# Node MLP: early prefetch of single-edge rows on GpSimd, and the edge-joining arithmetic split from the feature build on VectorE; later trips for the edge-block steps in `edge_chains`

A Trainium2 kernel in raw Bass, reviewed for correctness before it was run.

## The reference

~~~python
import numpy as np
import jax
import jax.numpy as jnp
def _softmax(x, axis=-1):
    return jax.nn.softmax(x, axis=axis)
def _gelu(x):
    return jax.nn.gelu(x, approximate=True)
def _silu(x):
    return jax.nn.silu(x)
def _sigmoid(x):
    return jax.nn.sigmoid(x)
def _layernorm(x, axis=-1, eps=1e-05):
    m = jnp.mean(x, axis=axis, keepdims=True)
    v = jnp.var(x, axis=axis, keepdims=True)
    return (x - m) / jnp.sqrt(v + eps)
def _scatter_add(tgt, idx, src, axis=0):
    return tgt.at[idx].add(src)
def _segment_sum(src, seg, n):
    return jax.ops.segment_sum(src, seg, n)
kernel_name = 'mk_gnn_preln_d2_gnn_r8_5284cc'
def setup_inputs(seed: int=0):
    np.random.seed(seed)
    _w = jnp.asarray
    def _rec_inputs():
        import jax
        import jax.numpy as jnp
        _gk = jax.random.key(seed)
        x = -0.0003713 + 1 * jax.random.normal(jax.random.fold_in(_gk, 1), (12500, 256), jnp.float32)
        src = jax.random.randint(jax.random.fold_in(_gk, 2), (200000,), 0, 12500, jnp.int32)
        dst = jnp.minimum((12500 * jax.random.uniform(jax.random.fold_in(_gk, 3), (200000,)) ** 2.0).astype(jnp.int32), 99999)
        _o = jnp.argsort(dst, stable=True)
        src = src[_o]
        dst = dst[_o]
        edge_attr_96 = -4.21973e-05 + 0.999841 * jax.random.normal(jax.random.fold_in(_gk, 12), (200000, 96), jnp.float32)
        return (x, src, dst, edge_attr_96)
    x, src, dst, edge_attr_96 = _rec_inputs()
    def _L0_gnn_setup():
        import jax, jax.numpy as jnp
        import numpy as np
        N_NODES = 6250
        N_EDGES = 100000
        EDGE_F = 96
        NODE_F = 256
        GLOB_F = 64
        HIDDEN = 1024
        N_GRAPHS = 8
        MLP_IN = NODE_F + 3 * EDGE_F + GLOB_F
        key = jax.random.key(seed)
        ks = jax.random.split(key, 9)
        x = jax.random.normal(ks[0], (N_NODES, NODE_F), dtype=jnp.float32)
        edge_attr = jax.random.normal(ks[1], (N_EDGES, EDGE_F), dtype=jnp.float32)
        u = jax.random.normal(ks[2], (N_GRAPHS, GLOB_F), dtype=jnp.float32)
        W1 = jax.random.normal(ks[3], (MLP_IN, HIDDEN), dtype=jnp.float32) * (1.0 / np.sqrt(MLP_IN))
        b1 = jax.random.normal(ks[4], (HIDDEN,), dtype=jnp.float32) * 0.01
        W2 = jax.random.normal(ks[5], (HIDDEN, NODE_F), dtype=jnp.float32) * (1.0 / np.sqrt(HIDDEN))
        b2 = jax.random.normal(ks[6], (NODE_F,), dtype=jnp.float32) * 0.01
        edge_index = jax.random.randint(ks[7], (2, N_EDGES), 0, N_NODES, dtype=jnp.int64 if jax.config.jax_enable_x64 else jnp.int32)
        batch = jnp.sort(jax.random.randint(ks[8], (N_NODES,), 0, N_GRAPHS, dtype=jnp.int32))
        return {'x': x, 'edge_attr': edge_attr, 'u': u, 'W1': W1, 'b1': b1, 'W2': W2, 'b2': b2, 'edge_index': edge_index, 'batch': batch}
    _L0_gnn_all = _L0_gnn_setup()
    _L0_gnn_in = {k: v for k, v in _L0_gnn_all.items() if k in ('u', 'W1', 'b1', 'W2', 'b2')}
    del _L0_gnn_all
    def _L1_gnn_setup():
        import jax, jax.numpy as jnp
        import numpy as np
        N = 6250
        E = 100000
        IN = 256
        HID = 64
        HEADS = 4
        OUT = 256
        NEG_SLOPE = 0.2
        def _gat_layer(x, src, dst, W, a_src, a_dst, b, heads, concat):
            n = x.shape[0]
            h = (x @ W).reshape(n, heads, -1)
            al_s = jnp.einsum('nhf,hf->nh', h, a_src)
            al_d = jnp.einsum('nhf,hf->nh', h, a_dst)
            e = jax.nn.leaky_relu(al_s[src] + al_d[dst], NEG_SLOPE)
            m = jax.lax.stop_gradient(jax.ops.segment_max(e, dst, num_segments=n))
            ex = jnp.exp(e - m[dst])
            denom = jax.ops.segment_sum(ex, dst, num_segments=n)
            alpha = ex / (denom[dst] + 1e-16)
            out = jax.ops.segment_sum(h[src] * alpha[:, :, None], dst, num_segments=n)
            out = out.reshape(n, -1) if concat else out.mean(axis=1)
            return out + b
        key = jax.random.key(seed)
        ks = jax.random.split(key, 12)
        s = 0.1
        return {'x': jax.random.normal(ks[0], (N, IN), jnp.float32), 'edge_index': jax.random.randint(ks[1], (2, E), 0, N, dtype=jnp.int32), 'W1': jax.random.normal(ks[2], (IN, HEADS * HID), jnp.float32) * s, 'att_src1': jax.random.normal(ks[3], (HEADS, HID), jnp.float32) * s, 'att_dst1': jax.random.normal(ks[4], (HEADS, HID), jnp.float32) * s, 'b1': jnp.zeros((HEADS * HID,), jnp.float32), 'W2': jax.random.normal(ks[5], (HEADS * HID, OUT), jnp.float32) * s, 'att_src2': jax.random.normal(ks[6], (1, OUT), jnp.float32) * s, 'att_dst2': jax.random.normal(ks[7], (1, OUT), jnp.float32) * s, 'b2': jnp.zeros((OUT,), jnp.float32)}
    _L1_gnn_all = _L1_gnn_setup()
    _L1_gnn_in = {k: v for k, v in _L1_gnn_all.items() if k in ('W1', 'att_src1', 'att_dst1', 'b1', 'W2', 'att_src2', 'att_dst2', 'b2')}
    del _L1_gnn_all
    return {'x': x, 'src': src, 'dst': dst, 'edge_attr_96': edge_attr_96, 'L0_gnn_u': _L0_gnn_in['u'], 'L0_gnn_W1': _L0_gnn_in['W1'], 'L0_gnn_b1': _L0_gnn_in['b1'], 'L0_gnn_W2': _L0_gnn_in['W2'], 'L0_gnn_b2': _L0_gnn_in['b2'], 'L1_gnn_W1': _L1_gnn_in['W1'], 'L1_gnn_att_src1': _L1_gnn_in['att_src1'], 'L1_gnn_att_dst1': _L1_gnn_in['att_dst1'], 'L1_gnn_b1': _L1_gnn_in['b1'], 'L1_gnn_W2': _L1_gnn_in['W2'], 'L1_gnn_att_src2': _L1_gnn_in['att_src2'], 'L1_gnn_att_dst2': _L1_gnn_in['att_dst2'], 'L1_gnn_b2': _L1_gnn_in['b2']}
def reference(x, src, dst, edge_attr_96, L0_gnn_u, L0_gnn_W1, L0_gnn_b1, L0_gnn_W2, L0_gnn_b2, L1_gnn_W1, L1_gnn_att_src1, L1_gnn_att_dst1, L1_gnn_b1, L1_gnn_W2, L1_gnn_att_src2, L1_gnn_att_dst2, L1_gnn_b2):
    import jax
    import jax.numpy as jnp
    def _L0_gnn_ref(x, edge_attr, u, W1, b1, W2, b2, edge_index, batch):
        import jax, jax.numpy as jnp
        import numpy as np
        N_NODES = 6250
        N_EDGES = 100000
        EDGE_F = 96
        NODE_F = 256
        GLOB_F = 64
        HIDDEN = 1024
        N_GRAPHS = 8
        MLP_IN = NODE_F + 3 * EDGE_F + GLOB_F
        col = edge_index[1]
        n = x.shape[0]
        out1 = jax.ops.segment_sum(edge_attr, col, num_segments=n)
        cnt = jax.ops.segment_sum(jnp.ones((edge_attr.shape[0], 1), edge_attr.dtype), col, num_segments=n)
        out2 = jax.ops.segment_max(edge_attr, col, num_segments=n)
        out2 = jnp.where(cnt > 0, out2, jnp.zeros_like(out2))
        out3 = out1 / jnp.maximum(cnt, 1.0)
        h = jnp.concatenate([x, out1, out2, out3, u[batch]], axis=1)
        h = jax.nn.relu(h @ W1 + b1) @ W2 + b2
        return h + x
    def _L1_gnn_ref(x, edge_index, W1, att_src1, att_dst1, b1, W2, att_src2, att_dst2, b2):
        import jax, jax.numpy as jnp
        import numpy as np
        N = 6250
        E = 100000
        IN = 256
        HID = 64
        HEADS = 4
        OUT = 256
        NEG_SLOPE = 0.2
        def _gat_layer(x, src, dst, W, a_src, a_dst, b, heads, concat):
            n = x.shape[0]
            h = (x @ W).reshape(n, heads, -1)
            al_s = jnp.einsum('nhf,hf->nh', h, a_src)
            al_d = jnp.einsum('nhf,hf->nh', h, a_dst)
            e = jax.nn.leaky_relu(al_s[src] + al_d[dst], NEG_SLOPE)
            m = jax.lax.stop_gradient(jax.ops.segment_max(e, dst, num_segments=n))
            ex = jnp.exp(e - m[dst])
            denom = jax.ops.segment_sum(ex, dst, num_segments=n)
            alpha = ex / (denom[dst] + 1e-16)
            out = jax.ops.segment_sum(h[src] * alpha[:, :, None], dst, num_segments=n)
            out = out.reshape(n, -1) if concat else out.mean(axis=1)
            return out + b
        n = x.shape[0]
        loop = jnp.arange(n, dtype=edge_index.dtype)
        ei = jnp.concatenate([edge_index, jnp.stack([loop, loop])], axis=1)
        src, dst = (ei[0], ei[1])
        h = _gat_layer(x, src, dst, W1, att_src1, att_dst1, b1, HEADS, True)
        h = jax.nn.elu(h)
        out = _gat_layer(h, src, dst, W2, att_src2, att_dst2, b2, 1, False)
        return out
    edge_index = jnp.stack([src, dst])
    batch0 = jnp.zeros((12500,), jnp.int32)
    h = jnp.maximum(_layernorm(x, axis=-1), 0.0)
    x = x + _L0_gnn_ref(h, edge_attr_96, L0_gnn_u, L0_gnn_W1, L0_gnn_b1, L0_gnn_W2, L0_gnn_b2, edge_index, batch0)
    h = jnp.maximum(_layernorm(x, axis=-1), 0.0)
    x = x + _L1_gnn_ref(h, edge_index, L1_gnn_W1, L1_gnn_att_src1, L1_gnn_att_dst1, L1_gnn_b1, L1_gnn_W2, L1_gnn_att_src2, L1_gnn_att_dst2, L1_gnn_b2)
    return x
_drawn_inputs = setup_inputs
def setup_inputs(seed=0):
    import zlib
    import numpy as np
    out = dict(_drawn_inputs(seed))
    spreads = {'L1_gnn_b1': (0.0, 0.1), 'L1_gnn_b2': (0.0, 0.1)}
    factors = {'L0_gnn_b1': 8.0, 'L0_gnn_b2': 8.0, 'L1_gnn_att_dst1': 3.874, 'L1_gnn_att_dst2': 5.247}
    for name, (base, spread) in spreads.items():
        noise = np.random.default_rng([zlib.crc32(name.encode()), seed]).standard_normal(out[name].shape)
        drawn = base * np.exp(spread * noise) if base else spread * noise
        out[name] = jnp.asarray(drawn.astype(out[name].dtype))
    for name, factor in factors.items():
        out[name] = (out[name] * factor).astype(out[name].dtype)
    return out
~~~

## The kernel before

This version passed the check below.

Parts that the change does not touch are left out, as marked.

~~~python
import numpy as np
from contextlib import ExitStack, contextmanager
import concourse.bass as bass
from concourse import mybir
F32 = mybir.dt.float32
BF16 = mybir.dt.bfloat16
I32 = mybir.dt.int32
ALU = mybir.AluOpType
ACT = mybir.ActivationFunctionType
AX = mybir.AxisListType
P = 128
XF = 256
EF = 96
BIG = 1e30
LN_EPS = 1e-5
PAD_NODE = 1 << 20
TB = 26
SLOTS = TB + 1
RECW = 3 * 4 * SLOTS + 1
TABW = 5 * P
ROWI = -(-TB // 16) * 16
class Shapes:
# ... lines 23 to 33 left out
def stage(nc, tag):
    used = []
    def sem(name):
        used.append(nc.alloc_semaphore(f"{tag}_{name}"))
# ... lines 38 to 49 left out
def item_lists(s, keep):
    width = s.KT * P
    return {name: keep["lists"][:, i * width:(i + 1) * width].rearrange("p (k e) -> p k e", e=P)
            for i, name in enumerate(("D", "Nx", "S"))}
def node_tiles(nc, eng, tiles, at, first, last):
    return nc.values_load_multi_w_load_instructions(
        tiles[0:1, at.par, first:last], engines=(eng.engine,), min_val=0, max_val=at.last,
        skip_runtime_bounds_check_because="an item's node tile is a count of tiles begun, NT at most")[1]
class Batch:
    def __init__(self, n, s):
        self.n, self.s = n, s
        self.par, self.fills = n % 2, n // 2
        self.last = s.NT - 1
    def plus(self, d):
        return Batch(self.n + d, self.s)
def over_batches(eng, s, step):
    for n in range(-1, s.NB):
        step(Batch(n, s), first=n < 0, chain=n + 1 < s.NB, ahead=n + 2 < s.NB, after=n + 3 < s.NB)
def attention(nc, s, H, keep, dr, table, acc, adt):
    NT, NI, NB = s.NT, s.NI, s.NB
    W = XF + 2 * H
    HT = H * TB
    D = XF // H
    QT = 8
    CHUNKS = [range(q, min(q + QT, TB)) for q in range(0, TB, QT)]
    NQ = len(CHUNKS)
    HEAD = 4
    EARLY = 12
    DG = EARLY // 4
    with stage(nc, f"attention{H}") as (c, sem):
        sb = lambda n, sh, dt=F32: c.enter_context(nc.sbuf_tensor(f"{n}{H}", sh, dt))
# ... lines 81 to 97 left out
        R = sb("R_", [1, H, SLOTS])
        Q = arow
# ... lines 100 to 105 left out
        pQ = c.enter_context(nc.psum_tensor(f"pQ{H}", [P, QT, P], F32))
        pA = c.enter_context(nc.psum_tensor(f"pA{H}", [P, 512], F32))
        pS = c.enter_context(nc.psum_tensor(f"pS{H}", [P, 512], F32))
        pG = [c.enter_context(nc.psum_tensor(f"pG{i}{H}", [P, 512], F32)) for i in range(4)]
# ... lines 110 to 136 left out
        PAIRS = TB // 2
        AG = (TB - EARLY) // 2
# ... lines 139 to 141 left out
        def _(sp):
            def load_drow(at):
                sp.dma_start(drow[0:5, at.par, :, :], dr["drow"][:, at.n * TB:(at.n + 1) * TB, :]).then_inc(drow_in[at.par], 16)
            def load_nodes(at):
                sp.dma_start(onehotT[:, :, :].rearrange("p k e -> p (k e)"),
                             dr["drow"][2:3, at.n * TB:(at.n + 1) * TB, :].rearrange("o k e -> o (k e)")
                             .to_broadcast([P, TB * P])).then_inc(nodes_in, 16)
            def load_tab(at):
                sp.dma_start(tabr[:, :],
                             dr["tab"][at.n * TB:(at.n + 1) * TB, :].unsqueeze(0)
                             .to_broadcast([H, TB, TABW])).then_inc(tabs_in, 16)
                sp.dma_start(recr[:, :], dr["rec"][at.n:at.n + 1, :]).then_inc(tabs_in, 16)
            def load_idx(at):
                sp.dma_start(idx[:, at.par, :], dr["src"][:, at.n * TB:(at.n + 1) * TB]).then_inc(idx_in[at.par], 16)
            def load_jpe(at):
                sp.dma_start(jrow_pe[:, at.par, 0:TB], dr["jrow"][:, at.n * TB:(at.n + 1) * TB]).then_inc(jpe_in[at.par], 16)
            def load_jv(at):
                sp.dma_start(jrow_v[:, at.par, 0:TB], dr["jrow"][:, at.n * TB:(at.n + 1) * TB]).then_inc(jv_in[at.par], 16)
            def step(b, first=False, chain=True, ahead=True, after=True):
                n, m, o = b.plus(1), b.plus(2), b.plus(3)
                if ahead:
# ... lines 163 to 191 left out
        def _(g):
            def gather(at, first=False):
                g.wait_ge(idx_in[at.par], at.fills * 16 + 16)
                for k in range(TB):
# ... lines 196 to 204 left out
        def _(pe):
            def spans(at, q, first=False):
                if q == 0:
                    pe.wait_ge(drow_in[at.par], at.fills * 16 + 16)
# ... lines 209 to 224 left out
            def aggregate(at, ks):
                for k in ks:
# ... lines 227 to 236 left out
                    if k % 2:
                        mm.then_inc(aggregated, 1)
            def step(b, first=False, chain=True, ahead=True, after=True):
                n, m = b.plus(1), b.plus(2)
                part = lambda i, j: aggregate(b, range(i, j)) if not first else None
# ... lines 242 to 287 left out
        def _(a):
# ... lines 289 to 293 left out
            def weigh(at, ks):
                for k in ks:
# ... lines 296 to 298 left out
                    if k % 2:
                        ins.then_inc(weighed_act, 1)
            def step(b, first=False, chain=True, ahead=True, after=True):
                n, m = b.plus(1), b.plus(2)
                if not chain:
# ... lines 304 to 325 left out
        def _(v):
            OPS = 12
# ... lines 328 to 340 left out
            def scores(at):
# ... lines 342 to 346 left out
                v.scalar_tensor_tensor(out=z[:, :, :], in0=zv, scalar=0.2, in1=zv,
                                       op0=ALU.mult, op1=ALU.max).then_inc(z_ready, 1)
            def local_maxima(at):
                done = linked(at.n)
# ... lines 351 to 355 left out
                v.tensor_tensor_scan(loc[:, ::-1], tab[:, 1, ::-1], fwd[:, ::-1], -BIG,
                                     ALU.add, ALU.max).then_inc(loc_ready, 1)
            def carries(at):
                n, par = at.n, at.par
# ... lines 360 to 366 left out
                v.tensor_tensor_scan(row(R[:, :, :]), row(recs[:, 0, :, :]), row(lrow[:, :, :]), -BIG,
                                     ALU.add, ALU.max).then_inc(vec, 1)
                done(v.tensor_tensor_scan(row(Q[:, :, :])[:, ::-1], row(recs[:, 1, :, :])[:, ::-1],
                                          row(arow[:, :, :])[:, ::-1], -BIG, ALU.add, ALU.max), 8)
# ... lines 371 to 376 left out
                done(v.tensor_tensor(mf[:, :].unsqueeze(2), lrow[:, :, 0:1], mf[:, :].unsqueeze(2), ALU.subtract), 12)
                v.tensor_scalar(fa[:, :], mf[:, :], 0.0, None, ALU.min).then_inc(cd_ready, 1)
            def maxima(at):
                n, par = at.n, at.par
                v.wait_ge(cols_ready, n * 2 + 2)
                v.scalar_tensor_tensor(out=m1[:, :], in0=tab[:, 2, :], scalar=psC[:, 0:1], in1=loc[:, :],
                                       op0=ALU.add, op1=ALU.max).then_inc(grown, 1)
                v.wait_ge(grown, n * 2 + 1)
                v.scalar_tensor_tensor(out=mx[:, :], in0=tab[:, 3, :], scalar=psC[:, 1:2], in1=m1[:, :],
                                       op0=ALU.add, op1=ALU.max).then_inc(grown, 1)
                v.wait_ge(grown, n * 2 + 2)
                v.tensor_tensor(zm[:, :], zt, mx[:, :], ALU.subtract).then_inc(zm_ready, 1)
# ... lines 389 to 399 left out
            def rescale(at, tile):
# ... lines 401 to 405 left out
                to = acc[:, bass.ds(tile, 1), XF:XF + H].rearrange("p o h -> p (o h)")
                v.tensor_tensor(to, to, scale[:, at.par, :], ALU.mult).then_inc(rescaled, 1)
                v.wait_ge(rescaled, at.n * 2 + 2)
            def add(at, tile, k):
# ... lines 410 to 413 left out
                to = acc[:, bass.ds(tile, 1), 0:W].rearrange("p o w -> p (o w)")
                v.tensor_tensor(to, to, pG[(k + 2 * at.par) % 4][:, 0:W], ALU.add).then_inc(added, 1)
            tiles = {}
            def step(b, first=False, chain=True, ahead=True, after=True):
                n = b.plus(1)
                def sums(i, j):
# ... lines 420 to 465 left out
class At:
    def __init__(self, turn, k, per=2):
# ... lines 468 to 471 left out
        self.half = turn + k // per
    def plus(self, d):
        return At(self.turn, self.k + d, self.per)
def steps(eng, first, loop_first, loop_end, end, step, per=2):
    for n in range(first, loop_first):
        step(At(0, n, per), n)
# ... lines 478 to 484 left out
def edge_chains(nc, s, io, dr, keep):
    NT, NP, NI, KT, ET = s.NT, s.NP, s.NI, s.KT, s.ET
    JB = 14
    NBL = NT // JB
    COUNTS = 3
    EW = s.EP // P
    G = next(g for g in range(16, 0, -1) if EW % g == 0)
    GB = G // 2
    BW = EW // 2
    BLOCKS = s.EP // 2
    NS = s.NT // 2
    HID = io["w1"].shape[1]
    HC = HID // P
    GF = io["u"].shape[1]
    N2 = 2 * P
    XB = 3
    NG = EW // G
    BUFS = 3
    with stage(nc, "edge_chains") as (c, sem):
        sb = lambda n, sh, dt=F32: c.enter_context(nc.sbuf_tensor(n, sh, dt))
# ... lines 505 to 535 left out
        pU = [c.enter_context(nc.psum_tensor(f"pU{i}", [P, 512], F32)) for i in range(3)]
# ... lines 537 to 586 left out
        pT = c.enter_context(nc.psum_tensor("pT_pre", [P, 2, N2], F32))
        pH = [c.enter_context(nc.psum_tensor(f"pH{i}", [P, 512], F32)) for i in range(4)]
# ... lines 589 to 603 left out
        nodes_ready, counted_act, full_ready = sem("nodes_ready"), sem("counted_act"), sem("full_ready")
        rows_in = [sem("rows_in0"), sem("rows_in1")]
        rows_used, parts, vec_s = sem("rows_used"), sem("parts"), sem("vec_s")
        end_ready, end_turned, nodes_turned = sem("end_ready"), sem("end_turned"), sem("nodes_turned")
        shifted, begun_ready, item_sums = sem("shifted"), sem("begun_ready"), sem("item_sums")
        jcol_ready, jcol_turned, icol_ready = sem("jcol_ready"), sem("jcol_turned"), sem("icol_ready")
        block = c.enter_context(nc.Block())
        LAST = (NG - 1) % BUFS
        eav = io["ea"].rearrange("(p e) f -> p e f", p=P)
        runv = dr["rows"][0:BLOCKS, :].rearrange("(p b) f -> p b f", p=P)
        xv = io["x"].rearrange("(s t p) f -> s p t f", p=P, t=2)
        PAIR = max(1, NG // NS)
        SPREADS = [(c0, min(512, ET - c0)) for c0 in range(0, ET, 512)]
        def counted_by(b):
            return -(-JB * (b + 1) // COUNTS) - 1
        FULL_AT = {PAIR * counted_by(b) + 5: b for b in range(NBL)}
        EDGES_AT = {g + 5: b for g, b in FULL_AT.items()}
        END_AT = max(EDGES_AT)
        TURN_AT = -(-END_AT // PAIR)
        NODES_AT, BEGUN_AT, ITEMS_AT, ROW_AT = END_AT + 4, END_AT + 7, END_AT + 10, END_AT + 13
        BLOCKS_AT = ITEMS_AT + 1
        HEADS_AT = ROW_AT + 3
        assert HEADS_AT < NG and PAIR == 2 and EW <= ET and G % 2 == 0
        @block.sync
        def _(sp):
            sp.dma_start(nat[:, :], io["dst"].rearrange("(p e) -> p e", p=P)).then_inc(nat_in, 16)
            sp.dma_start(nat_prev[:, :], io["dst_prev"].rearrange("(p e) -> p e", p=P)).then_inc(nat_in, 16)
            def load(g):
                sp.dma_start(ea[:, g % BUFS, :, :], eav[:, g * G:(g + 1) * G, :]).then_inc(ea_in[g % BUFS], 16)
            def load_x(n):
                sp.dma_start(x[:, n % XB, :, :], xv[n, :, :, :]).then_inc(x_in[n % XB], 16)
            for g in range(BUFS):
                load(g)
            sp.dma_start(w1h[:, :, :], io["w1"][0:XF, :].rearrange("(k p) n -> p k n", p=P)).then_inc(w_in, 16)
            sp.dma_start(w1u[:, :], io["w1"][XF + 3 * EF:XF + 3 * EF + GF, :]).then_inc(w_in, 16)
            sp.dma_start(b1[:, :], io["b1"].rearrange("(k p) -> p k", p=P), allow_slow_non_contiguous=True).then_inc(w_in, 16)
            sp.dma_start(u0[:, :], io["u"][0:1, :].rearrange("o f -> f o"), allow_slow_non_contiguous=True).then_inc(w_in, 16)
# ... lines 641 to 744 left out
        def _(g):
# ... lines 746 to 760 left out
            for b in range(NBL):
# ... lines 762 to 764 left out
                for q in range(JB):
# ... lines 766 to 768 left out
                    ).then_inc(rows_in[b % 2], 16)
            g.wait_ge(rows_used, NBL)
            g.wait_ge(icol_ready, 1)
            for name, of in (("D", "dst"), ("Nx", "dst_next"), ("S", "src")):
# ... lines 773 to 782 left out
            g.indirect_dma_start(out=fix[:, :, :].rearrange("p m f -> p (m f)"), out_offset=None, in_=dr["rows"],
                                 in_offset=bass.IndirectOffsetOnAxis(ap=head_i[:, 0:1], axis=0)).then_inc(fix_in, 16)
            g.wait_ge(fixed, 2)
            g.indirect_dma_start(out=dr["rows"], out_offset=bass.IndirectOffsetOnAxis(ap=head_i[:, 0:1], axis=0),
                                 in_=fix[:, :, :].rearrange("p m f -> p (m f)"), in_offset=None).then_inc(keep["fix_out"], 16)
        @block.tensor
        def _(pe):
# ... lines 790 to 796 left out
            for i, (c0, w) in enumerate(SPREADS):
                if i >= 2:
                    pe.wait_ge(spread_copied, i - 1)
                pe.matmul(pU[i % 2][:, 0:w], ones[:, :], last_f[:, c0:c0 + w], start=True, stop=True).then_inc(spread, 1)
            def items(n):
                if n == TURN_AT:
                    pe.wait_ge(end_ready, 1)
# ... lines 804 to 854 left out
        def _(v):
# ... lines 856 to 905 left out
            def begun_tiles():
# ... lines 907 to 915 left out
                v.sem_inc(begun_ready, 1)
            def items():
                v.wait_ge(item_sums, 1)
                done(v.tensor_scalar(jcol[:, :], pU[0][:, 256:256 + KT], -1.0, None, ALU.add))
# ... lines 920 to 1035 left out
            v.tensor_tensor_scan(carryT[:, 1, 1:P + 1], flagT[:, 1, :], endT[:, 1, :], carryT[:, 1, 0:1],
                                 ALU.add, ALU.max).then_inc(carried, 1)
            v.wait_ge(back, 1)
            v.tensor_copy(carry[:, :, :], pC[:, :, :]).then_inc(masked, 1)
# ... lines 1040 to 1043 left out
            v.scalar_tensor_tensor(out=fix[:, 1, :], in0=carry[:, 1, :], scalar=cut[:, 0:1], in1=fix[:, 1, :],
                                   op0=ALU.add, op1=ALU.max).then_inc(fixed, 1)
            v.wait_ge(fixed, 2)
def project_attention(v, chain, weights, att, tmp, H):
# ... lines 1048 to 1052 left out
def node_mlp(nc, s, io, dr, keep):
    NT, NS = s.NT, s.NT // 2
    HID = io["w1"].shape[1]
    HC = HID // P
    H = 4
    WG = XF + 2 * H
    N2 = 2 * P
    KK = HC // 2
    R = 3 * EF - 2 * P
    NI, KT, NB = s.NI, s.KT, s.NB
    LISTS = [(q, k0, min(4, KT - k0)) for q in range(2) for k0 in range(0, KT, 4)]
    TURN_LISTS = {3 + i: i for i in range(len(LISTS))}
    TURN_ENDS = 13
    turned_by = lambda n: sum(m <= n for m in (*TURN_LISTS, TURN_ENDS))
    with stage(nc, "node_mlp") as (c, sem):
        sb = lambda n, sh, dt=F32: c.enter_context(nc.sbuf_tensor(n, sh, dt))
        pb = lambda n: c.enter_context(nc.psum_tensor(n, [P, 512], F32))
# ... lines 1070 to 1149 left out
        LOOP = 19
        LOOP_END = LOOP + max(0, (NS - 2 - LOOP) // 2) * 2
# ... lines 1152 to 1154 left out
        tile2 = lambda view, n: view[bass.ds(n, 1), :, :, :].rearrange("o p t f -> (o p) t f")
        def all_steps(eng, step, first=-1):
            steps(eng, first, LOOP, LOOP_END, NS + 1, step)
        @block.sync
        def _(sp):
# ... lines 1160 to 1163 left out
            def step(at, n):
                if n is None or n + 2 < NS:
# ... lines 1166 to 1168 left out
                    if n is None or n + 2 >= 1:
                        sp.dma_start(x[:, nxt.par, :, :], tile2(xv, nxt.n)).then_inc(x_in[nxt.par], 16)
                        if n is None or n + 2 >= 2:
                            sp.wait_ge(m1_added, at.n * KK + (KK + 2))
                        sp.dma_start(pre[:, nxt.par, :, :], tile2(dr["pre"], nxt.n)).then_inc(pre_in[nxt.par], 16)
                prev = at.plus(-1)
                if n is None or n >= 1:
# ... lines 1176 to 1203 left out
                    sp.dma_start(dr["rec"], rec[:, :]).then_inc(lists_out, 16)
            sp.dma_start(x[:, 0, :, :], tile2(xv, 0)).then_inc(x_in[0], 16)
            sp.dma_start(pre[:, 0, :, :], tile2(dr["pre"], 0)).then_inc(pre_in[0], 16)
            sp.dma_start(b2[:, :], io["b2"].unsqueeze(0).to_broadcast([P, XF])).then_inc(b2_in, 16)
            sp.dma_start(w2[:, :, :], io["w2"].rearrange("(k p) n -> p k n", p=P)).then_inc(w2_in, 16)
            all_steps(sp, step)
            sp.wait_ge(lists_out, 16 * 9)
            sp.wait_ge(wg2_ready, 1)
            sp.dma_start(dr["wg2"], wg2[:, :, :]).then_inc(late_in, 16)
            sp.wait_ge(late_in, 16 * 4)
            for q in (x1_out, g_out):
                sp.wait_ge(q[0], 16 * ((NS + 1) // 2))
                sp.wait_ge(q[1], 16 * (NS // 2))
        @block.gpsimd
        def _(g):
            def step(at, n):
                if n is not None and n >= NS:
                    return
                if n is None or n >= 2:
                    g.wait_ge(feat_ready, at.n - 1)
                g.tensor_copy(idx[:, at.par, :, :], keep["gather"][:, :, bass.ds(at.n * 2, 2)]).then_inc(idx_ready, 1)
                g.wait_ge(idx_ready, at.n + 1)
                g.sem_inc(passed, 1)
                for t in range(2):
                    g.indirect_dma_start(
                        out=agg[:, at.par, t, :], out_offset=None, in_=dr["rows"],
                        in_offset=bass.IndirectOffsetOnAxis(ap=idx[:, at.par, 0, t:t + 1], axis=0),
                    ).then_inc(agg_in[at.par], 16)
                    for i in range(2):
                        g.indirect_dma_start(
                            out=lone_ea[:, at.par, t, i, :], out_offset=None, in_=io["ea"],
                            in_offset=bass.IndirectOffsetOnAxis(ap=idx[:, at.par, 1 + i, t:t + 1], axis=0),
                        ).then_inc(agg_in[at.par], 16)
            g.wait_ge(keep["fix_out"], 16)
            all_steps(g, step, first=0)
        @block.tensor
        def _(pe):
            pe.wait_ge(w1_in, 16 * 5)
            def turn_lists(nxt, n):
                pF = pF0[:, :].rearrange("p (k e) -> p k e", e=P)
                if n in TURN_LISTS:
                    q, k0, w = LISTS[TURN_LISTS[n]]
                    pe.wait_ge((isl_ready, srcf_ready)[q], 1)
                    pe.wait_ge(t_copied, nxt.n + 2)
                    for k in range(k0, k0 + w):
                        mm = pe.transpose(pF[:, k - k0, :], (isl, srcf)[q][:, k, :], keep["ident"][:, :])
                    mm.then_inc(list_turned, 1)
                if n == TURN_ENDS:
                    pe.wait_ge(ends_ready, 1)
                    pe.wait_ge(t_copied, nxt.n + 2)
                    for m in range(3):
                        pe.transpose(pF[0:KT, m, :], lasts[:, m, :], keep["ident"][:, :])
# ... lines 1256 to 1263 left out
            def step(at, n):
# ... lines 1265 to 1286 left out
                if n is None or n + 1 < NS:
                    pe.wait_ge(feat_ready, nxt.n + 1)
                    if n is not None and n - 1 in (*TURN_LISTS, TURN_ENDS):
                        pe.wait_ge(list_copied, turned_by(n - 1))
# ... lines 1291 to 1325 left out
        def _(a):
# ... lines 1327 to 1357 left out
            for m, name in enumerate(("g1_src", "g1_dst")):
                a.dma_start(att[:, m, :], io[name].rearrange("h d -> (h d)").unsqueeze(0)
                            .to_broadcast([P, XF])).then_inc(wg_in, 16)
            a.dma_start(g2b[:, :], io["g2_b"].unsqueeze(0).to_broadcast([P, XF])).then_inc(g2b_in, 16)
            a.dma_start(wg2[:, :, 0:XF], io["g2_w"].rearrange("(k p) n -> p k n", p=P)).then_inc(late_in, 16)
            for m, name in enumerate(("g2_src", "g2_dst")):
                a.dma_start(att2[:, m, :], io[name].rearrange("h d -> (h d)").unsqueeze(0)
                            .to_broadcast([P, XF])).then_inc(late_in, 16)
            all_steps(a, step)
        @block.vector
        def _(v):
# ... lines 1369 to 1373 left out
            def statistics(at, w, src):
# ... lines 1375 to 1381 left out
                v.wait_ge(stats[w], base + 4)
                v.tensor_scalar(var[:, w, :].unsqueeze(2), mv[:, w, :, 1:2], LN_EPS, None, ALU.add).then_inc(var_ready[w], 1)
            def inverse(at, w):
                v.wait_ge(root_ready[w], at.n + 1)
                v.reciprocal(rstd[:, w, :], root[:, w, :]).then_inc(stats[w], 1)
                v.wait_ge(stats[w], at.n * 5 + 5)
                v.scalar_tensor_tensor(out=nb[:, w, :].unsqueeze(2), in0=mv[:, w, :, 0:1], scalar=-1.0,
                                       in1=rstd[:, w, :].unsqueeze(2), op0=ALU.mult, op1=ALU.mult).then_inc(nb_ready[w], 1)
            def result(at, n):
                v.wait_ge(m2_ready, at.n + 1)
                v.tensor_tensor(x1[:, at.par, :, :], res[:, at.par, :, :],
                                pM2[:, :].rearrange("p (t f) -> p t f", t=2), ALU.add).then_inc(x1_ready, 1)
                v.wait_ge(x1_ready, at.n + 2)
                statistics(at, 1, x1[:, at.par, :, :])
            def biased(at, n):
                if n == 0:
                    v.wait_ge(g2b_in, 16)
                if n is None or n >= 2:
                    v.wait_ge(x1_out[at.par], at.half * 16)
                v.tensor_tensor(x1b[:, at.par, :, :], x1[:, at.par, :, :],
                                g2b[:, :].unsqueeze(1).to_broadcast([P, 2, XF]), ALU.add).then_inc(x1b_ready, 1)
            def features(at):
                v.wait_ge(agg_in[at.par], at.half * 96 + 96)
                lone = lambda i, j: keep["lone"][:, i, bass.ds(j, 1)]
                for t in range(2):
                    j = at.n * 2 + t
                    for m, (op0, op1) in enumerate(((ALU.mult, ALU.add), (ALU.add, ALU.max))):
                        v.scalar_tensor_tensor(out=mid[:, 0, t, m, :], in0=lone_ea[:, at.par, t, 0, :], scalar=lone(2 * m, j),
                                               in1=agg[:, at.par, t, m * EF:(m + 1) * EF], op0=op0, op1=op1).then_inc(mids, 1)
                for t in range(2):
                    j = at.n * 2 + t
                    for m, (op0, op1) in enumerate(((ALU.mult, ALU.add), (ALU.add, ALU.max))):
                        v.wait_ge(mids, at.n * 8 + (2 * t + m + 1))
                        to = feat[:, at.par, t, 0:EF] if m == 0 else mid[:, 1, t, 1, :]
                        v.scalar_tensor_tensor(out=to, in0=lone_ea[:, at.par, t, 1, :], scalar=lone(2 * m + 1, j),
                                               in1=mid[:, 0, t, m, :], op0=op0, op1=op1).then_inc(mids, 1)
                for t in range(2):
                    j = at.n * 2 + t
                    v.wait_ge(mids, at.n * 8 + (2 * t + 6))
                    v.tensor_scalar(feat[:, at.par, t, EF:2 * EF], mid[:, 1, t, 1, :],
                                    has[:, bass.ds(j, 1)], None, ALU.mult)
                    v.tensor_scalar(feat[:, at.par, t, 2 * EF:2 * P], feat[:, at.par, t, 0:EF - R],
                                    inv[:, bass.ds(j, 1)], None, ALU.mult)
                    ins = v.tensor_scalar(feat[:, at.par, t, 2 * P:3 * P].rearrange("p (g r) -> p g r", g=4),
                                          feat[:, at.par, t, EF - R:EF].unsqueeze(1).to_broadcast([P, 4, R]),
                                          inv[:, bass.ds(j, 1)], None, ALU.mult)
                ins.then_inc(feat_ready, 1)
            def add_first(at, kk):
                if kk == 0:
                    v.wait_ge(pre_in[at.par], at.half * 16 + 16)
                v.wait_ge(m1_ready, at.n * KK + (kk + 1))
                v.tensor_tensor(hid[:, at.par, 2 * kk:2 * kk + 2, :].rearrange("p k n -> p (k n)"), pM1[kk][:, :],
                                pre[:, at.par, 2 * kk:2 * kk + 2, :].rearrange("p k n -> p (k n)"), ALU.add).then_inc(m1_added, 1)
            def residual(at):
                v.wait_ge(h_ready, at.n * 2 + 2)
                v.tensor_tensor(res[:, at.par, :, :], x[:, at.par, :, :], hrow[:, at.par, :, :], ALU.add).then_inc(summed, 1)
                v.wait_ge(summed, at.n + 1)
                v.tensor_tensor(res[:, at.par, :, :], res[:, at.par, :, :],
                                b2[:, :].unsqueeze(1).to_broadcast([P, 2, XF]), ALU.add).then_inc(res_ready, 1)
            done = Chain(v, vec_i)
            def item_part(n):
# ... lines 1443 to 1522 left out
            def step(at, n):
                nxt, prev = at.plus(1), at.plus(-1)
                back = n is None or n >= 1
                front = n is None or n + 1 < NS
                mlp = n is None or 0 <= n < NS
                if back:
                    result(prev, None if n is None else n - 1)
                if mlp:
                    add_first(at, 0)
                if front:
                    v.wait_ge(x_in[nxt.par], nxt.half * 16 + 16)
                    statistics(nxt, 0, x[:, nxt.par, :, :])
                if back:
                    inverse(prev, 1)
                if mlp:
                    add_first(at, 1)
                if front:
                    inverse(nxt, 0)
                    features(nxt)
                if mlp:
                    add_first(at, 2)
                if back:
                    v.wait_ge(gt_ready, prev.n + 1)
                    v.tensor_copy(h1T[:, :, :].rearrange("p i n -> p (i n)"), pG[:, :]).then_inc(gt_copied, 1)
                if mlp:
                    add_first(at, 3)
                if front:
                    v.wait_ge(t_ready, nxt.n + 1)
                    v.tensor_copy(fT[:, nxt.par, 0:2, :].rearrange("p i n -> p (i n)"), pF0[:, :])
                    v.wait_ge(rest_ready, nxt.n + 1)
                    v.tensor_copy(fT[:, nxt.par, 2, :], pF1[:, 0:N2]).then_inc(t_copied, 1)
                if back:
                    for t in range(2):
                        v.wait_ge(go_ready, prev.n * 2 + (t + 1))
                        if t == 0 and (n is None or n >= 3):
                            v.wait_ge(g_out[prev.par], prev.half * 16)
                        v.tensor_copy(keep["ald"][:, bass.ds(prev.n * 2 + t, 1), :].rearrange("p o h -> p (o h)"),
                                      pGo[:, XF + H:WG])
                        v.tensor_copy(keep["als"][:, bass.ds(prev.n * 2 + t, 1), :].rearrange("p o h -> p (o h)"),
                                      pGo[:, XF:XF + H])
                        v.tensor_copy(grow[:, prev.par, t, :], pGo[:, 0:XF + H]).then_inc(go_copied, 1)
                        if n is not None and t == 0:
                            item_part(n)
                            lists_copied(n)
                if back:
                    biased(prev, None if n is None else n - 1)
                if front:
                    if n == -1:
                        v.wait_ge(b2_in, 16)
                    residual(nxt)
                if n == 0:
                    v.wait_ge(wg_in, 16 * 3)
                    project_attention(v, chain, wg, att, tmp, H)
                    v.sem_inc(projected, 1)
                if n == 16:
                    v.wait_ge(late_in, 16 * 3)
                    project_attention(v, chain, wg2, att2, tmp, 1)
# ... lines 1580 to 1606 left out
def close_first(nc, s, H, io, dr, keep, acc):
    NT, NS = s.NT, s.NT // 2
    D = XF // H
    WG = XF + 2
    N2 = 2 * P
    BUFS = 4
    with stage(nc, "close_first") as (c, sem):
        sb = lambda n, sh, dt=F32: c.enter_context(nc.sbuf_tensor(f"{n}_c1", sh, dt))
        pb = lambda n: c.enter_context(nc.psum_tensor(f"{n}_c1", [P, 512], F32))
# ... lines 1616 to 1630 left out
        pO = [c.enter_context(nc.psum_tensor(f"pO{i}_c1", [P, 2, 512], F32)) for i in range(2)]
# ... lines 1632 to 1638 left out
        LOOP = BUFS + 4
        LOOP_END = LOOP + max(0, (NS - BUFS - LOOP) // BUFS) * BUFS
        END = NS + 2
# ... lines 1642 to 1665 left out
        def _(g):
            def step(at, n):
                if n is not None and n >= NS:
                    return
                g.wait_ge(own_in[at.slot], at.half * 16 + 16)
                if n is None or n >= 2:
                    g.wait_ge(y_ready, at.n - 1)
                g.tensor_tensor(own[:, at.par, :, :].rearrange("p t (h d) -> p (t h) d", h=H),
                                hrow[:, at.slot, :, :].rearrange("p t (h d) -> p (t h) d", h=H),
                                two(gb, at.n).rearrange("p t h -> p (t h)").unsqueeze(2)
                                .to_broadcast([P, 2 * H, D]), ALU.mult).then_inc(own_ready, 1)
            g.wait_ge(e_ready, 2)
            steps(g, 0, LOOP, LOOP_END, END, step, BUFS)
# ... lines 1679 to 1704 left out
        def _(a):
# ... lines 1706 to 1708 left out
            def step(at, n):
# ... lines 1710 to 1720 left out
                if n is None or n >= 2:
                    prev = at.plus(-2)
                    a.wait_ge(o_ready, prev.n + 1)
                    if n is None or n - 2 >= BUFS:
                        a.wait_ge(out_done[prev.slot], prev.half * 16)
                    a.activation(two(keep["als"], prev.n)[:, :, 0:1], pO[prev.par][:, :, XF:XF + 1], ACT.Copy)
                    a.activation(two(keep["ald"], prev.n)[:, :, 0:1], pO[prev.par][:, :, XF + 1:XF + 2], ACT.Copy)
# ... lines 1728 to 1731 left out
        def _(v):
# ... lines 1733 to 1738 left out
            def scaled(at, n):
                if n is None or n >= 2:
                    v.wait_ge(y_ready, at.n - 1)
                v.tensor_tensor(t1[:, at.par, :, :].rearrange("p t (h d) -> p t h d", h=H),
                                two(acc, at.n)[:, :, 0:XF].rearrange("p t (h d) -> p t h d", h=H),
                                two(ga, at.n).unsqueeze(3).to_broadcast([P, 2, H, D]), ALU.mult).then_inc(summed, 1)
            def joined(at):
                v.wait_ge(summed, at.n + 1)
                v.wait_ge(own_ready, at.n + 1)
                v.tensor_tensor(y[:, at.par, :, :], t1[:, at.par, :, :], own[:, at.par, :, :], ALU.add).then_inc(y_ready, 1)
            def lowered(at):
                v.wait_ge(w_ready, at.n + 1)
                v.tensor_scalar(mn[:, :, :], w[:, at.par, :, :], 0.0, None, ALU.min).then_inc(mn_ready, 1)
            def elu(at, n):
                v.wait_ge(ex_ready, at.n + 1)
                if n is None or n >= 2:
                    v.wait_ge(o_ready, at.n - 1)
                v.scalar_tensor_tensor(out=h2T[:, at.par, :, :], in0=ex[:, :, :], scalar=-1.0, in1=w[:, at.par, :, :],
                                       op0=ALU.add, op1=ALU.max).then_inc(h2_ready, 1)
            def step(at, n):
                now = n is None or n < NS
# ... lines 1760 to 1770 left out
def close_last(nc, s, H, io, dr, keep, acc):
    NT, NS = s.NT, s.NT // 2
    BUFS = 6
    with stage(nc, "close_last") as (c, sem):
        sb = lambda n, sh, dt=F32: c.enter_context(nc.sbuf_tensor(f"{n}_c2", sh, dt))
# ... lines 1776 to 1786 left out
        LOOP = BUFS
        LOOP_END = LOOP + max(0, (NS - BUFS - LOOP) // BUFS) * BUFS
# ... lines 1789 to 1813 left out
        def _(v):
# ... lines 1815 to 1819 left out
            def step(at, n):
                v.wait_ge(own_in[at.slot], at.half * 32 + 32)
                tile = lambda ap, u: ap[:, bass.ds(at.n * 2 + u, 1), :].rearrange("p o f -> p (o f)")
                for u in range(2):
                    v.scalar_tensor_tensor(out=t1[:, at.par, u, :], in0=tile(acc, u)[:, 0:XF], scalar=tile(ga, u),
                                           in1=xrow[:, at.slot, u, :], op0=ALU.mult, op1=ALU.add).then_inc(summed, 1)
                if n is None or n >= BUFS:
                    v.wait_ge(out_done[at.slot], at.half * 16)
                for u in range(2):
                    v.wait_ge(summed, at.n * 2 + (u + 1))
# ... lines 1830 to 1832 left out
def setup(nc, s, keep):
    with stage(nc, "setup") as (c, sem):
        diag = c.enter_context(nc.sbuf_tensor("diag", [P, P], I32))
        cols = c.enter_context(nc.sbuf_tensor("cols", [P, P], I32))
# ... lines 1837 to 1850 left out
def gnn_layer_then_gat(nc, s, io):
    H1, H2 = io["g1_src"].shape[0], io["g2_src"].shape[0]
    dram = lambda n, sh, dt=F32: nc.dram_tensor(n, sh, dt).ap()
# ... lines 1854 to 1856 left out
    with ExitStack() as c:
        sb = lambda n, sh, dt=F32: c.enter_context(nc.sbuf_tensor(n, sh, dt))
        keep = dict(ident=sb("k_ident", [P, P]), iota=sb("k_iota", [P, P], BF16), ones=sb("k_ones", [P, 16]),
# ... lines 1860 to 1863 left out
                    items_in=c.enter_context(nc.semaphore("items_in")),
                    fix_out=c.enter_context(nc.semaphore("fix_out")))
        setup(nc, s, keep)
        with ExitStack() as c2:
            keep["lists"] = c2.enter_context(nc.sbuf_tensor("k_lists", [P, 3 * s.KT * P], I32))
            keep["jT"] = c2.enter_context(nc.sbuf_tensor("k_jT", [s.KT, P], I32))
            keep["gather"] = c2.enter_context(nc.sbuf_tensor("k_gather", [P, 3, s.NT], I32))
            keep["lone"] = c2.enter_context(nc.sbuf_tensor("k_lone", [P, 4, s.NT], F32))
# ... lines 1872 to 1874 left out
        for layer, H in ((1, H1), (2, H2)):
            with ExitStack() as c3:
                adt = c3.enter_context(nc.sbuf_tensor(f"adt{layer}", [P, s.NT, 3, H], BF16))
                attention(nc, s, H, keep, dr, dr[f"table{layer}"], acc, adt)
            (close_first if layer == 1 else close_last)(nc, s, H, io, dr, keep, acc)
_NAMES = dict(L0_gnn_u="u", L0_gnn_W1="w1", L0_gnn_b1="b1", L0_gnn_W2="w2", L0_gnn_b2="b2",
              L1_gnn_W1="g1_w", L1_gnn_att_src1="g1_src", L1_gnn_att_dst1="g1_dst", L1_gnn_b1="g1_b",
              L1_gnn_W2="g2_w", L1_gnn_att_src2="g2_src", L1_gnn_att_dst2="g2_dst", L1_gnn_b2="g2_b")
def kernel(**inputs):
# ... lines 1884 to 1899 left out
    io = {n: nc.dram_tensor(f"in_{n}", a.shape, mybir.dt.from_np(a.dtype), kind="ExternalInput").ap()
          for n, a in arrays.items()}
    io["out"] = nc.dram_tensor("out_x", (s.NP, XF), F32, kind="ExternalOutput").ap()
# ... lines 1903 to 1906 left out
~~~

## The change

The gathers of lone edge rows read only the input `ea`, so the first two node-tile pairs can start them before the wait on `fix_out`. For these two pairs only the gathers from `rows` still wait for `fix_out`. On VectorE the joining of lone edges moves to `joined_edges`, which runs ahead of `features` and sits behind the first `go_ready` copy, so GpSimd can refill its buffers sooner and the feature build is shorter. In `edge_chains`, the block steps in `FULL_AT` and `EDGES_AT` move a few trips later to give the row gathers more time.

~~~diff
--- before.py
+++ after.py
@@ -615,10 +615,10 @@
         PAIR = max(1, NG // NS)
         SPREADS = [(c0, min(512, ET - c0)) for c0 in range(0, ET, 512)]
         def counted_by(b):
             return -(-JB * (b + 1) // COUNTS) - 1
-        FULL_AT = {PAIR * counted_by(b) + 5: b for b in range(NBL)}
-        EDGES_AT = {g + 5: b for g, b in FULL_AT.items()}
+        FULL_AT = {PAIR * counted_by(b) + 6: b for b in range(NBL)}
+        EDGES_AT = {g + 7: b for g, b in FULL_AT.items()}
         END_AT = max(EDGES_AT)
         TURN_AT = -(-END_AT // PAIR)
         NODES_AT, BEGUN_AT, ITEMS_AT, ROW_AT = END_AT + 4, END_AT + 7, END_AT + 10, END_AT + 13
         BLOCKS_AT = ITEMS_AT + 1
@@ -1215,28 +1215,40 @@
                 sp.wait_ge(q[0], 16 * ((NS + 1) // 2))
                 sp.wait_ge(q[1], 16 * (NS // 2))
         @block.gpsimd
         def _(g):
-            def step(at, n):
-                if n is not None and n >= NS:
-                    return
-                if n is None or n >= 2:
-                    g.wait_ge(feat_ready, at.n - 1)
+            def numbers(at):
                 g.tensor_copy(idx[:, at.par, :, :], keep["gather"][:, :, bass.ds(at.n * 2, 2)]).then_inc(idx_ready, 1)
                 g.wait_ge(idx_ready, at.n + 1)
                 g.sem_inc(passed, 1)
+            def lone_edges(at):
+                for t in range(2):
+                    for i in range(2):
+                        g.indirect_dma_start(
+                            out=lone_ea[:, at.par, t, i, :], out_offset=None, in_=io["ea"],
+                            in_offset=bass.IndirectOffsetOnAxis(ap=idx[:, at.par, 1 + i, t:t + 1], axis=0),
+                        ).then_inc(agg_in[at.par], 16)
+            def last_pairs(at):
                 for t in range(2):
                     g.indirect_dma_start(
                         out=agg[:, at.par, t, :], out_offset=None, in_=dr["rows"],
                         in_offset=bass.IndirectOffsetOnAxis(ap=idx[:, at.par, 0, t:t + 1], axis=0),
                     ).then_inc(agg_in[at.par], 16)
-                    for i in range(2):
-                        g.indirect_dma_start(
-                            out=lone_ea[:, at.par, t, i, :], out_offset=None, in_=io["ea"],
-                            in_offset=bass.IndirectOffsetOnAxis(ap=idx[:, at.par, 1 + i, t:t + 1], axis=0),
-                        ).then_inc(agg_in[at.par], 16)
+            def step(at, n):
+                if n is not None and n >= NS:
+                    return
+                g.wait_ge(mids, at.n * 8 - 8)
+                numbers(at)
+                lone_edges(at)
+                last_pairs(at)
+            early = [At(0, n) for n in range(min(2, NS))]
+            for at in early:
+                numbers(at)
+                lone_edges(at)
             g.wait_ge(keep["fix_out"], 16)
-            all_steps(g, step, first=0)
+            for at in early:
+                last_pairs(at)
+            all_steps(g, step, first=2)
         @block.tensor
         def _(pe):
             pe.wait_ge(w1_in, 16 * 5)
             def turn_lists(nxt, n):
@@ -1399,32 +1411,36 @@
                 if n is None or n >= 2:
                     v.wait_ge(x1_out[at.par], at.half * 16)
                 v.tensor_tensor(x1b[:, at.par, :, :], x1[:, at.par, :, :],
                                 g2b[:, :].unsqueeze(1).to_broadcast([P, 2, XF]), ALU.add).then_inc(x1b_ready, 1)
+            def joined_edges(at, n):
+                v.wait_ge(agg_in[at.par], at.half * 96 + 96)
+                if n is None or n >= 1:
+                    v.wait_ge(feat_ready, at.n)
+                lone = lambda i, j: keep["lone"][:, i, bass.ds(j, 1)]
+                kinds = ((ALU.mult, ALU.add), (ALU.add, ALU.max))
+                for t in range(2):
+                    for m, (op0, op1) in enumerate(kinds):
+                        v.scalar_tensor_tensor(out=mid[:, 0, t, m, :], in0=lone_ea[:, at.par, t, 0, :],
+                                               scalar=lone(2 * m, at.n * 2 + t), in1=agg[:, at.par, t, m * EF:(m + 1) * EF],
+                                               op0=op0, op1=op1).then_inc(mids, 1)
+                for t in range(2):
+                    for m, (op0, op1) in enumerate(kinds):
+                        v.wait_ge(mids, at.n * 8 + (2 * t + m + 1))
+                        v.scalar_tensor_tensor(out=mid[:, 1, t, m, :], in0=lone_ea[:, at.par, t, 1, :],
+                                               scalar=lone(2 * m + 1, at.n * 2 + t), in1=mid[:, 0, t, m, :],
+                                               op0=op0, op1=op1).then_inc(mids, 1)
             def features(at):
-                v.wait_ge(agg_in[at.par], at.half * 96 + 96)
-                lone = lambda i, j: keep["lone"][:, i, bass.ds(j, 1)]
+                v.wait_ge(mids, at.n * 8 + 8)
                 for t in range(2):
                     j = at.n * 2 + t
-                    for m, (op0, op1) in enumerate(((ALU.mult, ALU.add), (ALU.add, ALU.max))):
-                        v.scalar_tensor_tensor(out=mid[:, 0, t, m, :], in0=lone_ea[:, at.par, t, 0, :], scalar=lone(2 * m, j),
-                                               in1=agg[:, at.par, t, m * EF:(m + 1) * EF], op0=op0, op1=op1).then_inc(mids, 1)
-                for t in range(2):
-                    j = at.n * 2 + t
-                    for m, (op0, op1) in enumerate(((ALU.mult, ALU.add), (ALU.add, ALU.max))):
-                        v.wait_ge(mids, at.n * 8 + (2 * t + m + 1))
-                        to = feat[:, at.par, t, 0:EF] if m == 0 else mid[:, 1, t, 1, :]
-                        v.scalar_tensor_tensor(out=to, in0=lone_ea[:, at.par, t, 1, :], scalar=lone(2 * m + 1, j),
-                                               in1=mid[:, 0, t, m, :], op0=op0, op1=op1).then_inc(mids, 1)
-                for t in range(2):
-                    j = at.n * 2 + t
-                    v.wait_ge(mids, at.n * 8 + (2 * t + 6))
-                    v.tensor_scalar(feat[:, at.par, t, EF:2 * EF], mid[:, 1, t, 1, :],
+                    whole = mid[:, 1, t, :, :]
+                    v.tensor_scalar(feat[:, at.par, t, 0:2 * EF], whole.rearrange("p m f -> p (m f)"),
                                     has[:, bass.ds(j, 1)], None, ALU.mult)
-                    v.tensor_scalar(feat[:, at.par, t, 2 * EF:2 * P], feat[:, at.par, t, 0:EF - R],
+                    v.tensor_scalar(feat[:, at.par, t, 2 * EF:2 * P], whole[:, 0, 0:EF - R],
                                     inv[:, bass.ds(j, 1)], None, ALU.mult)
                     ins = v.tensor_scalar(feat[:, at.par, t, 2 * P:3 * P].rearrange("p (g r) -> p g r", g=4),
-                                          feat[:, at.par, t, EF - R:EF].unsqueeze(1).to_broadcast([P, 4, R]),
+                                          whole[:, 0, EF - R:EF].unsqueeze(1).to_broadcast([P, 4, R]),
                                           inv[:, bass.ds(j, 1)], None, ALU.mult)
                 ins.then_inc(feat_ready, 1)
             def add_first(at, kk):
                 if kk == 0:
@@ -1537,8 +1553,10 @@
                 if mlp:
                     add_first(at, 1)
                 if front:
                     inverse(nxt, 0)
+                    if n is not None and n <= 0:
+                        joined_edges(nxt, n + 1)
                     features(nxt)
                 if mlp:
                     add_first(at, 2)
                 if back:
@@ -1560,8 +1578,10 @@
                                       pGo[:, XF + H:WG])
                         v.tensor_copy(keep["als"][:, bass.ds(prev.n * 2 + t, 1), :].rearrange("p o h -> p (o h)"),
                                       pGo[:, XF:XF + H])
                         v.tensor_copy(grow[:, prev.par, t, :], pGo[:, 0:XF + H]).then_inc(go_copied, 1)
+                        if t == 0 and (n is None or n + 2 < NS):
+                            joined_edges(at.plus(2), None if n is None else n + 2)
                         if n is not None and t == 0:
                             item_part(n)
                             lists_copied(n)
                 if back:
~~~

## The check

The check is the build for the chip, then a run in the instruction-level simulator with its race detector on. The run must end, and the outputs must be finite and agree with the reference within bounds. The ways it can end:

A. it passes
B. a data race: two accesses to the same memory (SBUF, PSUM or DRAM) that nothing orders, a PSUM bank conflict among them
C. a semaphore race: a wait that different increments can meet, or an increment or clear that is not ordered with a wait and can change what the wait sees
D. deadlock or hang: instructions wait on each other for ever, whether the build finds the cycle, the simulator stops, or the run times out
E. NaN or inf turns up in an output or on the way
F. wrong values: finite, but they differ from the reference by more than the check allows
G. a read of memory that was never written or still holds another tile's data, or an access out of bounds
H. the build refuses the kernel: no space, an operand or instruction that the hardware rules do not allow, or a check of the builder such as low-precision accumulation
I. the chip stops the program with an error

## The review, before the run

**Sizes.** 12500 nodes give NT = 98 and NS = 49. HID = 1024 gives KK = 4. The node MLP steps run n = -1..18 unrolled, 19..46 in the loop (`n is None`), and 47..49 as a tail.

**Who joins which pair (least trusted).** `features(nxt)` runs in every step with `front`, for pair n+1. It opens with `v.wait_ge(mids, at.n * 8 + 8)`. Only `joined_edges` increments `mids`, 8 per pair, and it has two call sites.

- `if n is not None and n <= 0: joined_edges(nxt, n + 1)` covers n = -1 (pair 0) and n = 0 (pair 1).
- `joined_edges(at.plus(2), ...)` stands in the `for t in range(2)` loop under `if back:`, and `back = n is None or n >= 1`. Its first trip is n = 1, which joins pair 3.

Pair 2 would need the second site at n = 0, where `back` is false, or the first site at n = 1, where `n <= 0` is false. Neither runs.

Trip by trip:
- n = -1: pair 0 is joined, `mids` = 8, and `features(0)` waits for 8.
- n = 0: pair 1 is joined, `mids` = 16, and `features(1)` waits for 16.
- n = 1: `features(2)` waits for 24 while `mids` stands at 16.

The next increments would come from `joined_edges` of pair 3, later in VectorE's own program order. VectorE never gets there. No other engine increments `mids`; `joined_edges` is new, so no omitted line can call it. PE then waits on `feat_ready`, GpSimd's step for pair 4 waits for `mids` 24, and everything stops. A bound of `n <= 1` would have closed the gap.

**End of the range.** The loop joins pairs 21..48. At n = 47, `n + 2 < NS` is false and `features(48)` has its pair. Only the start has the hole.

**GpSimd buffers.** Step n waits `mids >= n*8 - 8`, so pair n-2 is joined. VectorE had already passed `agg_in[at.par]` for that pair, so `idx`, `agg` and `lone_ea` of that parity are free. Each pair still adds 2·3·16 = 96 to `agg_in[par]`, matching `at.half * 96 + 96`. The two early pairs use different parities.

**`mid` reuse.** `joined_edges` waits `feat_ready >= at.n`, so all earlier readers of `mid` have finished. Stage-two operations wait on their own stage-one operation. `features` waits for all eight. Safe.

**Feature values.** The sum half is now multiplied by `has`. A node without edges then gets 0 times a finite sum, provided the gathered row holds no sentinel in its sum half. The mean reads `whole[:, 0, ...]`, the unmasked sum. For nodes with edges the result is unchanged.

**Early gathers.** `lone_edges` reads only `io["ea"]`, and `last_pairs` still follows `fix_out`. The scatter that raises `fix_out` reads `fix` and `head_i`. If those buffers share addresses with `idx` or `lone_ea`, the early writes need to be ordered after it. The allocation lines are not shown, so this is a small remaining risk.

**`edge_chains` timing.** `counted_by` gives 4, 9, 13, 18, 23, 27, 32. `FULL_AT` is then 14, 24, 32, 42, 52, 60, 70 and `EDGES_AT` is 21, 31, 39, 49, 59, 67, 77. No keys collide, and each block's edges precede the next full. END_AT = 77, TURN_AT = 39 and HEADS_AT = 93. With NG at least 98 (`PAIR == 2`), the assertion holds. `NODES_AT - PAIR*TURN_AT` drops from 4 to 3. If that were too tight, the failure would also be a hang.

**Build.** The flattened `whole` is contiguous, and operand shapes and partitions agree. Nothing here looks illegal.

Chances: A 2%, B 4%, C 2%, D 88%, E 1%, F 1%, G 1%, H 1%, I 0%.

Forecast: D.

## The result

The version deadlocked.

~~~text
DeadlockException: Deadlock detected!
simulate(): machine quiescent with 30 timeline(s) still parked — deadlock:
  core 0 I-11272: parked on SemWait { wait: SyncWait { sync_type: semaphore, id: 137, ant_name: Some("node_mlp_m1_added"), wait_mode: sem_ge_imm, wait_value: Some(9), wait_reg: None }, receive_overhead_ns: 8 }
  core 0 I-11274: parked on DeviceAcquire { device: Engine { engine: Activation, component: WAIT_STAGE }, role: OTHER, parts: DeviceParts { mask: 65535, mode: 0 } }
  core 0 I-11275: parked on DeviceAcquire { device: Engine { engine: Activation, component: WAIT_STAGE }, role: OTHER, parts: DeviceParts { mask: 65535, mode: 0 } }
  core 0 I-11277: parked on DeviceAcquire { device: Engine { engine: Activation, component: WAIT_STAGE }, role: OTHER, parts: DeviceParts { mask: 65535, mode: 0 } }
  core 0 I-11279: parked on DeviceAcquire { device: Engine { engine: Activation, component: WAIT_STAGE }, role: OTHER, parts: DeviceParts { mask: 65535, mode: 0 } }
  core 0 I-11281: parked on DeviceAcquire { device: Engine { engine: Activation, component: WAIT_STAGE }, role: OTHER, parts: DeviceParts { mask: 65535, mode: 0 } }
  core 0 I-11283: parked on DeviceAcquire { device: Engine { engine: Activation, component: WAIT_STAGE }, role: OTHER, parts: DeviceParts { mask: 65535, mode: 0 } }
  core 0 I-11285: parked on DeviceAcquire { device: Engine { engine: Activation, component: WAIT_STAGE }, role: OTHER, parts: DeviceParts { mask: 65535, mode: 0 } }
  core 0 I-11286: parked on DeviceAcquire { device: Engine { engine: Activation, component: WAIT_STAGE }, role: OTHER, parts: DeviceParts { mask: 65535, mode: 0 } }
  core 0 I-11293: parked on DeviceAcquire { device: Engine { engine: Activation, component: ISSUE_QUEUE }, role: OTHER, parts: DeviceParts { mask: 65535, mode: 0 } }
  core 0 I-11853: parked on SemWait { wait: SyncWait { sync_type: semaphore, id: 117, ant_name: Some("node_mlp_mids"), wait_mode: sem_ge_imm, wait_value: Some(24), wait_reg: None }, receive_overhead_ns: 7 }
  core 0 I-11854: parked on DeviceAcquire { device: Engine { engine: DVE, component: WAIT_STAGE }, role: OTHER, parts: DeviceParts { mask: 65535, mode: 0 } }
  core 0 I-11855: parked on DeviceAcquire { device: Engine { engine: DVE, component: WAIT_STAGE }, role: OTHER, parts: DeviceParts { mask: 65535, mode: 0 } }
  core 0 I-11856: parked on DeviceAcquire { device: Engine { engine: DVE, component: WAIT_STAGE }, role: OTHER, parts: DeviceParts { mask: 65535, mode: 0 } }
  core 0 I-1185
~~~

## The repair

A later version passed the same check. Against the failing version:

~~~diff
--- before.py
+++ after.py
@@ -1548,19 +1548,19 @@
                 if front:
                     v.wait_ge(x_in[nxt.par], nxt.half * 16 + 16)
                     statistics(nxt, 0, x[:, nxt.par, :, :])
                 if back:
                     inverse(prev, 1)
                 if mlp:
                     add_first(at, 1)
                 if front:
                     inverse(nxt, 0)
-                    if n is not None and n <= 0:
+                    if n is not None and n <= 1:
                         joined_edges(nxt, n + 1)
                     features(nxt)
                 if mlp:
                     add_first(at, 2)
                 if back:
                     v.wait_ge(gt_ready, prev.n + 1)
                     v.tensor_copy(h1T[:, :, :].rearrange("p i n -> p (i n)"), pG[:, :]).then_inc(gt_copied, 1)
                 if mlp:
                     add_first(at, 3)
~~~

## Why

**The lines at fault.** After the change only `joined_edges` increments `mids`, eight times per pair, and `features` opens with `v.wait_ge(mids, at.n * 8 + 8)`. Every pair therefore needs exactly one `joined_edges` call on VectorE before its `features` call. There are two call sites:

- `if n is not None and n <= 0:` followed by `joined_edges(nxt, n + 1)` covers pairs 0 and 1, at steps n = -1 and n = 0.
- `joined_edges(at.plus(2), None if n is None else n + 2)` stands under `if back:`, and `back = n is None or n >= 1`. Its first trip is n = 1, and it joins pair 3.

Pair 2 has no call. The lookahead site would have had to run at n = 0 to reach it, but `back` is false there.

**Order of events.** After step n = 0, `mids` is 16, and `features` of pairs 0 and 1 have passed their waits for 8 and 16. In step n = 1, VectorE reaches `features(nxt)` for pair 2 and waits for 2 · 8 + 8 = 24. The tool prints this wait: `node_mlp_mids`, `wait_value: Some(24)`, with DVE instructions parked behind it. By the code GpSimd's step for pair 4 waits for 24 as well, but the ids that follow the printed entry directly are DVE's.

The next increments of `mids` in the code belong to pair 3. They stand later in the same step, in the `t == 0` copy, on the same engine. The waiter precedes the holder in one in-order stream, so VectorE blocks itself. No other engine increments `mids`.

Pair 3's call could not have stood in for pair 2's in any case. It waits `feat_ready` at 3, and pair 2's features are part of that count.

**The other printed waiter.** ScalarE is parked on `node_mlp_m1_added` for 9. In step n = 1 `add_first(at, 0)` and `add_first(at, 1)` precede `features`, while `add_first(at, 2)` and `add_first(at, 3)` follow it. ScalarE therefore waits for adds that stand behind VectorE's wait.

The printed adds amount to 4 + 2 = 6 by then. Why ScalarE waits for 9 rather than 7 depends on lines left out. Two increments from elsewhere would make the third add of pair 1 the ninth. SP's wait on `KK + 2` fits that reading, but nothing shown proves it.

**The repair.** `n <= 1` adds a call for pair 2 at step n = 1, directly before its `features`. Its own waits can be met:

- Its `feat_ready` wait is for 2, and pairs 0 and 1 are done.
- GpSimd's step for pair 2 waits for `mids` at 8, which was reached at n = -1, so its gathers, which count on `agg_in[0]`, can arrive.

`mids` then reaches 24. The lookahead site takes pair 3 later in the same step, and each later step takes one pair up to 48. This cures the fault, since the missing arithmetic for pair 2 is now performed. Lowering this wait to 16 would have let `features` build pair 2 from pair 1's `mid`, and pair 3's first second-stage wait, for 25, would then have found `mids` at 20 (not run).

The one-line repair leaves the rest of the change in place: the early gathers before `fix_out`, the multiplication of the sum half by `has`, and the later trips in `edge_chains`. The repaired version passes with all of them, so they had no part in the hang.

**Not settled.** The tool's list is cut off, so the waits of PE, SP and GpSimd are not seen.

## On a chip

The chip would hang too: VectorE's queue is strict FIFO (the Trainium skill, "TensorE: Matmul & The Clock Gate"), and by the code the increments that would release its wait are never issued. An unsatisfiable semaphore wait is a listed cause of hangs in "Debugging Trainium Hangs", and the run would end at the execution timeout; this was not run on a chip.

## The review in hindsight

The review found the fault and forecast D. The deciding step was listing, for each call site of `joined_edges`, the pairs it covers, and seeing that pair 2 "would need the second site at n = 0, where `back` is false, or the first site at n = 1, where `n <= 0` is false". The trip table then gave "`features(2)` waits for 24 while `mids` stands at 16", and 24 is the value the tool printed. It also named the bound `n <= 1`, which is the repair.

Two places it left as small risks, the early gathers against `fix_out` and the narrower gap between `TURN_AT` and `NODES_AT`, are unchanged in the version that passed.

## What to carry to other kernels

When a step is moved to run ahead inside a software pipeline, list which items the prologue calls cover and which the steady-state call covers, and check that they join without a gap. The lookahead distance alone is not enough. A guard around the new position, here `back`, delays the first steady-state trip, and the prologue must cover one item more for each trip lost. Then compare the running semaphore count with the consumer's wait over the first few trips, keeping in mind that an engine cannot be released by an increment further down its own stream.
